# A change to a kernel

A Trainium2 kernel in Tile for eight cores. Each change is traced through the code before it is run; then its result is given, and at the end why.

## The inputs

From the reference program:

~~~python
kernel_name = 'mk_seq_preln_d1_jaxref_r8_a8c573'
_drawn_inputs = setup_float32
def setup_float32(seed: int=0):
    np.random.seed(seed)
    _w = jnp.asarray
    def _L0_attn_setup():
        import jax, jax.numpy as jnp
        import numpy as np
        B, T, E, H = (2, 256, 128, 16)
        D = E // H
        key = jax.random.key(0)
        k = jax.random.split(key, 6)
        return {'x': jax.random.normal(k[0], (B, T, E), dtype=jnp.float32), 'w_att_val': jax.random.normal(k[1], (H, D, D), dtype=jnp.float32) * (6.0 / D) ** 0.5, 'wv_w': jax.random.normal(k[2], (E, E), dtype=jnp.float32) * E ** (-0.5), 'wv_b': jnp.zeros((E,), dtype=jnp.float32), 'out_w': jax.random.normal(k[3], (E, E), dtype=jnp.float32) * E ** (-0.5), 'out_b': jnp.zeros((E,), dtype=jnp.float32)}
    _L0_attn_in = _L0_attn_setup()
    def _L0_ffn_setup():
        import jax, jax.numpy as jnp
        import numpy as np
        B, T, C, E, K, CAP, H = (8, 256, 128, 8, 2, 512, 512)
        key = jax.random.key(0)
        ks = jax.random.split(key, 6)
        s = 0.02
        return {'x': jax.random.normal(ks[0], (B, T, C), jnp.float32), 'rw1': s * jax.random.normal(ks[1], (C, H), jnp.float32), 'rb1': jnp.zeros((H,), jnp.float32), 'rw2': s * jax.random.normal(ks[2], (H, E), jnp.float32), 'rb2': jnp.zeros((E,), jnp.float32), 'ew1': s * jax.random.normal(ks[3], (E, C, H), jnp.float32), 'eb1': jnp.zeros((E, H), jnp.float32), 'ew2': s * jax.random.normal(ks[4], (E, H, C), jnp.float32), 'eb2': jnp.zeros((E, C), jnp.float32)}
    _L0_ffn_in = _L0_ffn_setup()
    _d = {'L0_attn_x': _L0_attn_in['x'], 'L0_attn_w_att_val': _L0_attn_in['w_att_val'], 'L0_attn_wv_w': _L0_attn_in['wv_w'], 'L0_attn_wv_b': _L0_attn_in['wv_b'], 'L0_attn_out_w': _L0_attn_in['out_w'], 'L0_attn_out_b': _L0_attn_in['out_b'], 'L0_ffn_rw1': _L0_ffn_in['rw1'], 'L0_ffn_rb1': _L0_ffn_in['rb1'], 'L0_ffn_rw2': _L0_ffn_in['rw2'], 'L0_ffn_rb2': _L0_ffn_in['rb2'], 'L0_ffn_ew1': _L0_ffn_in['ew1'], 'L0_ffn_eb1': _L0_ffn_in['eb1'], 'L0_ffn_ew2': _L0_ffn_in['ew2'], 'L0_ffn_eb2': _L0_ffn_in['eb2']}
    _x0 = _d['L0_attn_x']
    _d['L0_attn_x'] = jax.random.normal(jax.random.fold_in(jax.random.key(0), 1), (8, 512, 128), dtype=_x0.dtype)
    del _x0
    return _d
def setup_float32(seed=0):
    import zlib
    import numpy as np
    out = dict(_drawn_inputs(seed))
    spreads = {'L0_attn_wv_b': (0.0, 0.1),
     'L0_attn_out_b': (0.0, 0.1),
     'L0_ffn_rb1': (0.0, 0.1),
     'L0_ffn_rb2': (0.0, 0.1),
     'L0_ffn_eb1': (0.0, 0.757),
     'L0_ffn_eb2': (0.0, 0.1)}
    factors = {'L0_ffn_ew1': 2.693}
    for name, (base, spread) in spreads.items():
        noise = np.random.default_rng([zlib.crc32(name.encode()), seed]).standard_normal(out[name].shape)
        drawn = base * np.exp(spread * noise) if base else spread * noise
        out[name] = jnp.asarray(drawn.astype(out[name].dtype))
    for name, factor in factors.items():
        out[name] = (out[name] * factor).astype(out[name].dtype)
    return out
def setup_inputs():
    return {k: jnp.asarray(v).astype(jnp.bfloat16) for k, v in setup_float32(0).items()}
~~~

## The kernel

This version passes the check below.

~~~python
import numpy as np
import ml_dtypes
import concourse.bass as bass
import concourse.tile as tile
from concourse import mybir
from concourse.replica_groups import get_dma_mask_from_physical
from concourse.libnrt import CoreAddress, logical_to_physical_core_id
BF = mybir.dt.bfloat16
F32 = mybir.dt.float32
AF = mybir.ActivationFunctionType
OP = mybir.AluOpType
PSUM = bass.MemoryType.PSUM
def input_shard_spec():
    return {"L0_attn_x": (("core_a", "core_b", "hbm"), None, None)}
def kernel(tc, ins, outs):
    nc = tc.nc
    out = outs[0]
    x_d = ins["L0_attn_x"]
    NCH, NH, D, E, NE, HID = 4, 16, 8, 128, 8, 512
    cmat = np.zeros((128, 256), np.float32)
    cmat[:, 0:128] = np.eye(128)
    cmat[:, 128:256] = np.triu(np.ones((128, 128)), 1)
    cmat_d = nc.inline_tensor(cmat.astype(ml_dtypes.bfloat16), name="cmat")
    rk = np.zeros((8, 8, 128), np.float32)
    for p in range(8):
        rk[p, :p, :] = 1.0
    rk_d = nc.inline_tensor(rk, name="rankmask")
    with (
        tc.tile_pool(name="const", bufs=1) as cp,
        tc.tile_pool(name="pp", bufs=3) as pp,
        tc.tile_pool(name="wk", bufs=2) as wk,
        tc.tile_pool(name="sc", bufs=2, space=PSUM) as scp,
        tc.tile_pool(name="zp", bufs=2, space=PSUM) as zp,
        tc.tile_pool(name="mp", bufs=1, space=PSUM) as mp,
        tc.tile_pool(name="op", bufs=1, space=PSUM) as op_,
    ):
        xt = cp.tile([128, NCH, E], BF, name="xt")
        nc.sync.dma_start(out=xt[:], in_=x_d.rearrange("b (p c) e -> p (b c) e", c=NCH))
        cm = cp.tile([128, 256], BF, name="cm")
        nc.sync.dma_start(out=cm[:], in_=cmat_d[:])
        ident, tri = cm[:, 0:128], cm[:, 128:256]
        wbd = cp.tile([128, 4, 128], BF, name="wbd")
        nc.gpsimd.memset(wbd[:], 0.0)
        watt = ins["L0_attn_w_att_val"].rearrange("(g j) d e -> j d g e", j=4)
        for j in range(4):
            nc.sync.dma_start(out=wbd[32 * j:32 * j + 8, :, 32 * j:32 * j + 8], in_=watt[j])
        wvn = cp.tile([128, 128], BF, name="wvn")
        nc.sync.dma_start(out=wvn[:], in_=ins["L0_attn_wv_w"][:, :])
        won = cp.tile([128, 128], BF, name="won")
        nc.sync.dma_start(out=won[:], in_=ins["L0_attn_out_w"][:, :])
        wvb = cp.tile([128, 1], BF, name="wvb")
        nc.sync.dma_start(out=wvb[:], in_=ins["L0_attn_wv_b"].rearrange("(p o) -> p o", o=1))
        rows = cp.tile([1, 128 + 8], BF, name="rows")
        nc.sync.dma_start(out=rows[:, 0:128], in_=ins["L0_attn_out_b"].rearrange("(o e) -> o e", o=1))
        nc.sync.dma_start(out=rows[:, 128:136], in_=ins["L0_ffn_rb2"].rearrange("(o e) -> o e", o=1))
        outb, rb2 = rows[:, 0:128], rows[:, 128:136]
        wraw = cp.tile([128, 9, HID], BF, name="wraw")
        wlast = cp.tile([128, 9, HID], BF, name="wlast")
        w1 = cp.tile([128, 9, HID], BF, name="w1")
        w2 = cp.tile([128, NE, 4, E], BF, name="w2")
        rw2 = cp.tile([128, 4, NE], BF, name="rw2")
        b2b = cp.tile([128, NE, E], BF, name="b2b")
        rw1_d, ew1_d = ins["L0_ffn_rw1"], ins["L0_ffn_ew1"]
        nc.gpsimd.dma_start(out=wraw[:, 0, :], in_=rw1_d[:, :])
        nc.gpsimd.dma_start(out=wlast[:, 0, :], in_=rw1_d[127:128, :].broadcast_to([128, HID]))
        nc.gpsimd.dma_start(out=wraw[:, 1:9, :], in_=ew1_d.rearrange("e c h -> c e h"))
        nc.gpsimd.dma_start(
            out=wlast[:, 1:9, :],
            in_=ew1_d[:, 127:128, :].rearrange("e c h -> c e h").broadcast_to([128, NE, HID]),
        )
        nc.gpsimd.dma_start(out=rw2[:], in_=ins["L0_ffn_rw2"].rearrange("(j p) e -> p j e", p=128))
        nc.gpsimd.dma_start(out=w2[:], in_=ins["L0_ffn_ew2"].rearrange("e (j p) c -> p e j c", p=128))
        nc.gpsimd.dma_start(
            out=b2b[:],
            in_=ins["L0_ffn_eb2"].rearrange("(o e) c -> o e c", o=1).broadcast_to([128, NE, E]),
        )
        pid = nc.sync.partition_id()
        rmask = cp.tile([8, 128], F32, name="rmask")
        nc.sync.dma_start(out=rmask[:], in_=rk_d[bass.ds(pid, 1)].rearrange("o r m -> (o r) m"))
        cnt_sb = cp.tile([1, 8], F32, name="cnt_sb")
        cnt_all = cp.tile([8, 8], F32, name="cnt_all")
        mine = cp.tile([128, NCH, E], BF, name="mine")
        fin = cp.tile([128, 8, NCH * E], BF, name="fin")
        nc.vector.memset(fin[:].bitcast(mybir.dt.uint32), 0)
        ones_row = cp.tile([1, 128], BF, name="ones_row")
        nc.vector.memset(ones_row[:], 1.0)
        ones_col = cp.tile([128, 1], BF, name="ones_col")
        nc.vector.memset(ones_col[:], 1.0)
        eps = cp.tile([128, 1], F32, name="eps")
        nc.vector.memset(eps[:], 1e-5)
        groups = [list(range(8))]
        with tc.collective(replica_groups=groups, sems=2, shared_outs=[cnt_all[:], fin[:]]) as cc:
            s_cnt, s_fin = cc.sems
            xpad = cp.tile([128, NCH, NH, 32], BF, name="xpad")
            nc.gpsimd.memset(xpad[:].bitcast(mybir.dt.uint32), 0)
            nc.gpsimd.memset(xpad[:, :, :, 8:9], 1.0)
            st = wk.tile([128, NCH, 6], F32, name="st")
            mv = wk.tile([128, NCH, 2], F32, name="mv")
            for c in range(NCH):
                nc.vector.bn_stats(out=st[:, c, :], in_=xt[:, c, :])
            for c in range(NCH):
                nc.vector.bn_aggr(out=mv[:, c, :], in_=st[:, c, :])
            lnv = wk.tile([128, NCH], F32, name="lnv")
            rstd = wk.tile([128, NCH], F32, name="rstd")
            nc.scalar.preload_act_table_set("natural_log_exp_and_others")
            nc.scalar.activation(lnv[:], mv[:, :, 1], AF.Ln, bias=eps[:])
            nc.scalar.activation(rstd[:], lnv[:], AF.Exp, scale=-0.5)
            for c in range(NCH):
                nc.vector.tensor_scalar(
                    out=xpad[:, c, :, 0:8],
                    in0=xt[:, c, :].rearrange("p (h d) -> p h d", d=8),
                    scalar1=mv[:, c, 0:1], scalar2=rstd[:, c:c + 1],
                    op0=OP.subtract, op1=OP.mult,
                )
            xg = cp.tile([128, 4, 512], BF, name="xg")
            xw = cp.tile([128, 4, 512], BF, name="xw")
            scale = 1.0 / float(np.sqrt(8.0))
            def make_group(g):
                t = zp.tile([128, 512], BF, name="z")
                for c in range(NCH):
                    nc.tensor.transpose(t[:, 128 * c:128 * c + 128], xpad[:, c, 4 * g:4 * g + 4, :], ident)
                nc.vector.tensor_copy(out=xg[:, g, :], in_=t[:])
                t2 = zp.tile([128, 512], F32, name="z")
                nc.tensor.matmul(t2[:], lhsT=wbd[:, g, :], rhs=xg[:, g, :], start=True, stop=True)
                if g == 0:
                    nc.scalar.activation(xw[:, g, :], t2[:], AF.Copy, scale=scale)
                else:
                    nc.vector.tensor_scalar(out=xw[:, g, :], in0=t2[:], scalar1=scale, scalar2=None, op0=OP.mult)
            wvT = cp.tile([128, 128], BF, name="wvT")
            woT = cp.tile([128, 128], BF, name="woT")
            xT = cp.tile([128, 512], BF, name="xT")
            vaug = cp.tile([128, NCH, NH, 9], BF, name="vaug")
            xres = cp.tile([128, NCH, E], F32, name="xres")
            nc.gpsimd.memset(vaug[:, :, :, 8:9], 1.0)
            make_group(0)
            t = zp.tile([128, 256], BF, name="z")
            nc.tensor.transpose(t[:, 0:128], wvn[:], ident)
            nc.tensor.transpose(t[:, 128:256], won[:], ident)
            nc.vector.tensor_copy(out=wvT[:], in_=t[:, 0:128])
            nc.vector.tensor_copy(out=woT[:], in_=t[:, 128:256])
            t = zp.tile([128, 512], BF, name="z")
            xn = cp.tile([128, NCH, 128], BF, name="xn")
            nc.gpsimd.tensor_copy(out=xn[:].rearrange("p c (h d) -> p (c h) d", d=8), in_=xpad[:, :, :, 0:8].rearrange("p c h d -> p (c h) d"))
            for c in range(NCH):
                nc.tensor.transpose(t[:, 128 * c:128 * c + 128], xn[:, c, :], ident)
            nc.vector.tensor_copy(out=xT[:], in_=t[:])
            t = zp.tile([128, NCH, NH, 8], F32, name="z")
            for c in range(NCH):
                nc.tensor.matmul(t[:, c, :, :], lhsT=xT[:, 128 * c:128 * c + 128], rhs=wvT[:], start=True, stop=True)
            nc.vector.tensor_copy(out=vaug[:, :, :, 0:8], in_=t[:])
            for g in range(1, 4):
                make_group(g)
            t = zp.tile([128, 128], F32, name="z")
            nc.tensor.matmul(t[:], lhsT=wvb[:].broadcast_to([128, 128]), rhs=woT[:], start=True, stop=False)
            nc.tensor.matmul(t[:], lhsT=ones_row[:], rhs=outb, start=False, stop=True)
            cb = cp.tile([128, 128], F32, name="cb")
            nc.vector.tensor_copy(out=cb[:], in_=t[:])
            for c in range(NCH):
                nc.gpsimd.tensor_tensor(out=xres[:, c, :], in0=xt[:, c, :], in1=cb[:], op=OP.add)
            for i in range(9):
                nc.gpsimd.tensor_tensor(out=w1[:, i, :], in0=wraw[:, i, :], in1=wlast[:, i, :], op=OP.subtract)
            nc.gpsimd.dma_start(out=w1[127:128, 0, :], in_=ins["L0_ffn_rb1"].rearrange("(o h) -> o h", o=1))
            nc.gpsimd.dma_start(out=w1[127:128, 1:9, :], in_=ins["L0_ffn_eb1"].rearrange("(o e) h -> o e h", o=1))
            x1 = cp.tile([128, NCH, E], F32, name="x1")
            x2T = cp.tile([128, NCH, 128], BF, name="x2T")
            yall = cp.tile([128, NCH, NE, E], BF, name="yall")
            mask = cp.tile([128, NCH, NE], BF, name="mask")
            gate = cp.tile([128, NCH, NE], F32, name="gate")
            x2 = [cp.tile([128, 128], BF, name=f"x2_{i}") for i in range(2)]
            for i in range(2):
                nc.gpsimd.memset(x2[i][:, 127:128], 1.0)
            ops_ = {}
            def scores(c, u):
                g, q = divmod(u, 2)
                ps = scp.tile([128, 2, 4, 128], F32, name="s")
                for s in range(4):
                    for jj in range(2):
                        r0 = 32 * (2 * q + jj)
                        nc.tensor.matmul(
                            ps[:, jj, s, :],
                            lhsT=xg[r0:r0 + 9, g, 128 * s:128 * s + 128],
                            rhs=xw[r0:r0 + 9, g, 128 * c:128 * c + 128],
                            start=True, stop=True,
                        )
                pt = pp.tile([128, 2, 4, 128], BF, name="p")
                nc.scalar.activation(pt[:], ps[:], AF.Exp)
                return pt
            def pv(c, u, pt):
                if u == 0:
                    ops_[c] = op_.tile([128, NH, 9], F32, name="o")
                for jj in range(2):
                    h = 2 * u + jj
                    for s in range(4):
                        nc.tensor.matmul(
                            ops_[c][:, h, :], lhsT=pt[:, jj, s, :], rhs=vaug[:, s, h, :],
                            start=(s == 0), stop=(s == 3),
                        )
            def post(c):
                o = ops_[c]
                rz = wk.tile([128, NH, 1], F32, name="rz")
                nc.vector.reciprocal(out=rz[:], in_=o[:, :, 8:9])
                on = wk.tile([128, NH, 8], BF, name="on")
                nc.vector.tensor_tensor(out=on[:], in0=o[:, :, 0:8], in1=rz[:].broadcast_to([128, NH, 8]), op=OP.mult)
                t = zp.tile([128, 128], BF, name="z")
                nc.tensor.transpose(t[:], on[:].rearrange("p h d -> p (h d)"), ident)
                oT = wk.tile([128, 128], BF, name="oT")
                nc.vector.tensor_copy(out=oT[:], in_=t[:])
                t = zp.tile([128, 128], F32, name="z")
                nc.tensor.matmul(t[:], lhsT=oT[:], rhs=woT[:], start=True, stop=True)
                nc.vector.tensor_tensor(out=x1[:, c, :], in0=t[:], in1=xres[:, c, :], op=OP.add)
                st2 = wk.tile([128, 6], F32, name="st2")
                mv2 = wk.tile([128, 2], F32, name="mv2")
                nc.vector.bn_stats(out=st2[:], in_=x1[:, c, :])
                nc.vector.bn_aggr(out=mv2[:], in_=st2[:])
                l2 = wk.tile([128, 1], F32, name="l2")
                r2 = wk.tile([128, 1], F32, name="r2")
                nc.scalar.activation(l2[:], mv2[:, 1:2], AF.Ln, bias=eps[:])
                nc.scalar.activation(r2[:], l2[:], AF.Exp, scale=-0.5)
                xx = x2[c % 2]
                nc.vector.tensor_scalar(
                    out=xx[:, 0:127], in0=x1[:, c, 0:127], scalar1=mv2[:, 0:1], scalar2=r2[:],
                    op0=OP.subtract, op1=OP.mult,
                )
                t = zp.tile([128, 128], BF, name="z")
                nc.tensor.transpose(t[:], xx[:], ident)
                nc.vector.tensor_copy(out=x2T[:, c, :], in_=t[:])
                z = zp.tile([128, 4, 128], F32, name="z")
                for j in range(4):
                    nc.tensor.matmul(z[:, j, :], lhsT=w1[:, 0, 128 * j:128 * j + 128], rhs=x2T[:, c, :], start=True, stop=True)
                hr = wk.tile([128, 4, 128], BF, name="hr")
                nc.vector.tensor_scalar(out=hr[:], in0=z[:], scalar1=0.0, scalar2=None, op0=OP.max)
                lg = zp.tile([128, 8], F32, name="z")
                for j in range(4):
                    nc.tensor.matmul(lg[:], lhsT=hr[:, j, :], rhs=rw2[:, j, :], start=(j == 0), stop=False)
                nc.tensor.matmul(lg[:], lhsT=ones_row[:], rhs=rb2, start=False, stop=True)
                ls = wk.tile([128, 8], F32, name="ls")
                nc.vector.tensor_copy(out=ls[:], in_=lg[:])
                mx = wk.tile([128, 8], F32, name="mx")
                nc.vector.max(out=mx[:], in_=ls[:])
                nc.vector.tensor_scalar(out=mask[:, c, :], in0=ls[:], scalar1=mx[:, 1:2], scalar2=None, op0=OP.is_ge)
                ng = wk.tile([128, 1], F32, name="ng")
                nc.vector.tensor_scalar(out=ng[:], in0=mx[:, 0:1], scalar1=-1.0, scalar2=None, op0=OP.mult)
                ex = wk.tile([128, 8], F32, name="ex")
                nc.scalar.activation(ex[:], ls[:], AF.Exp, bias=ng[:])
                eg = wk.tile([128, 8], F32, name="eg")
                sm = wk.tile([128, 1], F32, name="sm")
                nc.vector.scalar_tensor_tensor(
                    out=eg[:], in0=ls[:], scalar=mx[:, 1:2], in1=ex[:], op0=OP.is_ge, op1=OP.mult, accum_out=sm[:],
                )
                rs = wk.tile([128, 1], F32, name="rs")
                nc.vector.reciprocal(out=rs[:], in_=sm[:])
                nc.vector.tensor_scalar(out=gate[:, c, :], in0=eg[:], scalar1=rs[:], scalar2=None, op0=OP.mult)
            ys = {}
            def ffn(c, e, tail):
                z = zp.tile([128, 4, 128], F32, name="z")
                for j in range(4):
                    nc.tensor.matmul(z[:, j, :], lhsT=w1[:, 1 + e, 128 * j:128 * j + 128], rhs=x2T[:, c, :], start=True, stop=True)
                hh = pp.tile([128, 4, 128], BF, name="h")
                if tail and e % 2 == 0:
                    nc.scalar.activation(hh[:], z[:], AF.Relu)
                else:
                    nc.vector.tensor_scalar(out=hh[:], in0=z[:], scalar1=0.0, scalar2=None, op0=OP.max)
                if e % 4 == 0:
                    ys[c] = mp.tile([128, 4, E], F32, name="m")
                for j in range(4):
                    nc.tensor.matmul(ys[c][:, e % 4, :], lhsT=hh[:, j, :], rhs=w2[:, e, j, :], start=(j == 0), stop=(j == 3))
                if e % 4 == 3:
                    nc.vector.tensor_tensor(out=yall[:, c, e - 3:e + 1, :], in0=ys[c][:], in1=b2b[:, e - 3:e + 1, :], op=OP.add)
            prev = None
            for c in range(NCH):
                for u in range(8):
                    pt = scores(c, u)
                    if prev is not None:
                        pv(*prev)
                        if prev[1] == 7:
                            post(prev[0])
                    prev = (c, u, pt)
                    k = 8 * c + u - 11
                    if 0 <= k:
                        ffn(k // 8, k % 8, False)
            pv(*prev)
            post(3)
            cps = zp.tile([1, 8], F32, name="z")
            for c in range(NCH):
                nc.tensor.matmul(cps[:], lhsT=ones_col[:], rhs=mask[:, c, :], start=(c == 0), stop=(c == 3))
            nc.vector.tensor_copy(out=cnt_sb[:], in_=cps[:])
            inc = cc.remote_dma_broadcast_einops(cnt_all[:], cnt_sb[:], remote_sem=s_cnt, repeat="R p c -> S (R p) c")
            cc.wait_inc(s_cnt, inc, acquire=[cnt_all[:]])
            for k in range(21, 32):
                ffn(k // 8, k % 8, True)
            po = op_.tile([128, NCH, NE], F32, name="o")
            for cq in range(NCH):
                nc.tensor.matmul(
                    po[:], lhsT=tri, rhs=mask[:, cq:cq + 1, :].broadcast_to([128, NCH, NE]), start=(cq == 0), stop=False,
                )
            for cq in range(NCH):
                for c in range(cq + 1, NCH):
                    nc.tensor.matmul(po[:, c, :], lhsT=ident, rhs=mask[:, cq, :], start=False, stop=False)
            for c in range(NCH):
                nc.tensor.matmul(po[:, c, :], lhsT=rmask[:], rhs=cnt_all[:], start=False, stop=(c == 3))
            gk = wk.tile([128, NCH, NE], F32, name="gk")
            nc.vector.scalar_tensor_tensor(out=gk[:], in0=po[:], scalar=512.0, in1=gate[:], op0=OP.is_lt, op1=OP.mult)
            for c in range(NCH):
                acc = wk.tile([128, E], F32, name="acc")
                nc.vector.scalar_tensor_tensor(
                    out=acc[:], in0=yall[:, c, 0, :], scalar=gk[:, c, 0:1], in1=x1[:, c, :], op0=OP.mult, op1=OP.add)
                for e in range(1, NE):
                    last = e == NE - 1
                    nxt = mine[:, c, :] if last else wk.tile([128, E], F32, name="acc")[:]
                    nc.vector.scalar_tensor_tensor(
                        out=nxt, in0=yall[:, c, e, :], scalar=gk[:, c, e:e + 1], in1=acc[:] if e == 1 else cur,
                        op0=OP.mult, op1=OP.add)
                    cur = nxt
            for arm in tc.SwitchCoreId([mybir.EngineType.Pool], n=128):
                r = arm.logical % 8
                if r == 0:
                    total = 0
                    for q in range(1, 8):
                        sender = logical_to_physical_core_id(arm.logical + q, 0)
                        total += bin(get_dma_mask_from_physical(sender, arm.pa.phys)).count("1")
                    cc.wait_inc(s_fin, total, acquire=[fin[:]])
                else:
                    tgt = CoreAddress.from_physical(logical_to_physical_core_id(arm.logical - r, 0))
                    tp = logical_to_physical_core_id(arm.logical - r, 0)
                    cc.remote_dma(
                        fin[:, r, :], mine[:].rearrange("p c e -> p (c e)"), remote_sem=s_fin,
                        pid=tgt.pnc, routing_id=tgt.rid,
                        dma_engine_mask=get_dma_mask_from_physical(arm.pa.phys, tp),
                    )
            ov = out.rearrange("b (p c) e -> p b (c e)", c=NCH)
            nc.sync.dma_start(out=ov[:, 0, :], in_=mine[:].rearrange("p c e -> p (c e)"))
            nc.sync.dma_start(out=ov[:, 1:8, :], in_=fin[:, 1:8, :])
~~~

## The check

Each version is built for the chip and then run in the instruction-level simulator with its race detector on. The run must end, and the outputs must be finite and agree with the reference within bounds. A version can fail by a data race, a semaphore race, a deadlock, NaN or inf, wrong values, a read of memory that it has not written, or a refusal by the build. The simulator fills memory that was never written with NaN and refuses most reads of bytes that still belong to an earlier tile. Tile gives a tile its slot at its first write; tiles of one tag take their slots in the order in which the code first writes them, while other ready work may be reordered; a deadlock over slots is found when the kernel is built.

## Change 1, to the kernel above

~~~diff
--- before.py
+++ after.py
@@ -17,14 +17,17 @@
     out = outs[0]
     x_d = ins["L0_attn_x"]
     NCH, NH, D, E, NE, HID = 4, 16, 8, 128, 8, 512
-    cmat = np.zeros((128, 256), np.float32)
+    cmat = np.zeros((128, 272), np.float32)
     cmat[:, 0:128] = np.eye(128)
     cmat[:, 128:256] = np.triu(np.ones((128, 128)), 1)
+    cmat[np.arange(128), 256 + np.arange(128) // 8] = 1.0
     cmat_d = nc.inline_tensor(cmat.astype(ml_dtypes.bfloat16), name="cmat")
     rk = np.zeros((8, 8, 128), np.float32)
     for p in range(8):
         rk[p, :p, :] = 1.0
     rk_d = nc.inline_tensor(rk, name="rankmask")
+    SCALE = 1.0 / float(np.sqrt(8.0))
+    groups = [list(range(8))]
     with (
         tc.tile_pool(name="const", bufs=1) as cp,
         tc.tile_pool(name="pp", bufs=3) as pp,
@@ -35,65 +38,73 @@
         tc.tile_pool(name="op", bufs=1, space=PSUM) as op_,
     ):
         xt = cp.tile([128, NCH, E], BF, name="xt")
-        nc.sync.dma_start(out=xt[:], in_=x_d.rearrange("b (p c) e -> p (b c) e", c=NCH))
-        cm = cp.tile([128, 256], BF, name="cm")
-        nc.sync.dma_start(out=cm[:], in_=cmat_d[:])
-        ident, tri = cm[:, 0:128], cm[:, 128:256]
-        wbd = cp.tile([128, 4, 128], BF, name="wbd")
-        nc.gpsimd.memset(wbd[:], 0.0)
-        watt = ins["L0_attn_w_att_val"].rearrange("(g j) d e -> j d g e", j=4)
-        for j in range(4):
-            nc.sync.dma_start(out=wbd[32 * j:32 * j + 8, :, 32 * j:32 * j + 8], in_=watt[j])
+        cm = cp.tile([128, 272], BF, name="cm")
+        watt = cp.tile([128, 8], BF, name="watt")
         wvn = cp.tile([128, 128], BF, name="wvn")
-        nc.sync.dma_start(out=wvn[:], in_=ins["L0_attn_wv_w"][:, :])
         won = cp.tile([128, 128], BF, name="won")
-        nc.sync.dma_start(out=won[:], in_=ins["L0_attn_out_w"][:, :])
         wvb = cp.tile([128, 1], BF, name="wvb")
-        nc.sync.dma_start(out=wvb[:], in_=ins["L0_attn_wv_b"].rearrange("(p o) -> p o", o=1))
-        rows = cp.tile([1, 128 + 8], BF, name="rows")
-        nc.sync.dma_start(out=rows[:, 0:128], in_=ins["L0_attn_out_b"].rearrange("(o e) -> o e", o=1))
-        nc.sync.dma_start(out=rows[:, 128:136], in_=ins["L0_ffn_rb2"].rearrange("(o e) -> o e", o=1))
-        outb, rb2 = rows[:, 0:128], rows[:, 128:136]
+        outb = cp.tile([1, 128], BF, name="outb")
+        rb2b = cp.tile([128, NE], BF, name="rb2b")
         wraw = cp.tile([128, 9, HID], BF, name="wraw")
         wlast = cp.tile([128, 9, HID], BF, name="wlast")
         w1 = cp.tile([128, 9, HID], BF, name="w1")
         w2 = cp.tile([128, NE, 4, E], BF, name="w2")
         rw2 = cp.tile([128, 4, NE], BF, name="rw2")
         b2b = cp.tile([128, NE, E], BF, name="b2b")
+        rmask = cp.tile([8, 128], F32, name="rmask")
+        ident, tri, hmask = cm[:, 0:128], cm[:, 128:256], cm[:, 256:272]
         rw1_d, ew1_d = ins["L0_ffn_rw1"], ins["L0_ffn_ew1"]
-        nc.gpsimd.dma_start(out=wraw[:, 0, :], in_=rw1_d[:, :])
-        nc.gpsimd.dma_start(out=wlast[:, 0, :], in_=rw1_d[127:128, :].broadcast_to([128, HID]))
-        nc.gpsimd.dma_start(out=wraw[:, 1:9, :], in_=ew1_d.rearrange("e c h -> c e h"))
-        nc.gpsimd.dma_start(
+        nc.sync.dma_start(out=xt[:], in_=x_d.rearrange("b (p c) e -> p (b c) e", c=NCH))
+        nc.scalar.dma_start(out=cm[:], in_=cmat_d[:])
+        nc.scalar.dma_start(out=watt[:], in_=ins["L0_attn_w_att_val"].rearrange("h d e -> (h d) e"))
+        nc.sync.dma_start(out=wvn[:], in_=ins["L0_attn_wv_w"][:, :])
+        nc.sync.dma_start(out=won[:], in_=ins["L0_attn_out_w"][:, :])
+        nc.sync.dma_start(out=wraw[:, 0, :], in_=rw1_d[:, :])
+        nc.sync.dma_start(out=wlast[:, 0, :], in_=rw1_d[127:128, :].broadcast_to([128, HID]))
+        nc.sync.dma_start(out=wvb[:], in_=ins["L0_attn_wv_b"].rearrange("(p o) -> p o", o=1))
+        nc.sync.dma_start(out=outb[:], in_=ins["L0_attn_out_b"].rearrange("(o e) -> o e", o=1))
+        nc.sync.dma_start(out=wraw[:, 1:9, :], in_=ew1_d.rearrange("e c h -> c e h"))
+        nc.sync.dma_start(
             out=wlast[:, 1:9, :],
             in_=ew1_d[:, 127:128, :].rearrange("e c h -> c e h").broadcast_to([128, NE, HID]),
         )
-        nc.gpsimd.dma_start(out=rw2[:], in_=ins["L0_ffn_rw2"].rearrange("(j p) e -> p j e", p=128))
-        nc.gpsimd.dma_start(out=w2[:], in_=ins["L0_ffn_ew2"].rearrange("e (j p) c -> p e j c", p=128))
-        nc.gpsimd.dma_start(
+        nc.sync.dma_start(out=rw2[:], in_=ins["L0_ffn_rw2"].rearrange("(j p) e -> p j e", p=128))
+        nc.sync.dma_start(
+            out=rb2b[:], in_=ins["L0_ffn_rb2"].rearrange("(o e) -> o e", o=1).broadcast_to([128, NE]))
+        nc.sync.dma_start(out=w2[:], in_=ins["L0_ffn_ew2"].rearrange("e (j p) c -> p e j c", p=128))
+        nc.sync.dma_start(
             out=b2b[:],
             in_=ins["L0_ffn_eb2"].rearrange("(o e) c -> o e c", o=1).broadcast_to([128, NE, E]),
         )
         pid = nc.sync.partition_id()
-        rmask = cp.tile([8, 128], F32, name="rmask")
         nc.sync.dma_start(out=rmask[:], in_=rk_d[bass.ds(pid, 1)].rearrange("o r m -> (o r) m"))
         cnt_sb = cp.tile([1, 8], F32, name="cnt_sb")
         cnt_all = cp.tile([8, 8], F32, name="cnt_all")
         mine = cp.tile([128, NCH, E], BF, name="mine")
         fin = cp.tile([128, 8, NCH * E], BF, name="fin")
-        nc.vector.memset(fin[:].bitcast(mybir.dt.uint32), 0)
         ones_row = cp.tile([1, 128], BF, name="ones_row")
+        ones_col = cp.tile([128, 1], BF, name="ones_col")
+        eps = cp.tile([128, 1], F32, name="eps")
+        vaug = cp.tile([128, NCH, NH, 9], BF, name="vaug")
+        xh = [cp.tile([128, 512], BF, name=f"xh{i}") for i in range(2)]
+        xwd = cp.tile([128, NH, 512], BF, name="xwd")
+        wvh = [cp.tile([128, 128], BF, name=f"wvh{i}") for i in range(2)]
+        half = [slice(0, 64), slice(64, 128)]
+        x2 = [cp.tile([128, 128], BF, name=f"x2_{i}") for i in range(2)]
+        nc.vector.memset(eps[:], 1e-5)
+        for i in range(2):
+            nc.vector.memset(xh[i][half[1 - i], :], 1.0)
+            nc.vector.memset(wvh[i][half[1 - i], :], 0.0)
         nc.vector.memset(ones_row[:], 1.0)
-        ones_col = cp.tile([128, 1], BF, name="ones_col")
         nc.vector.memset(ones_col[:], 1.0)
-        eps = cp.tile([128, 1], F32, name="eps")
-        nc.vector.memset(eps[:], 1e-5)
-        groups = [list(range(8))]
-        with tc.collective(replica_groups=groups, sems=2, shared_outs=[cnt_all[:], fin[:]]) as cc:
+        for i in range(2):
+            nc.gpsimd.memset(xwd[half[1 - i], 8 * i:8 * i + 8, :].bitcast(mybir.dt.uint32), 0)
+        nc.gpsimd.memset(vaug[:, :, :, 8:9], 1.0)
+        for i in range(2):
+            nc.gpsimd.memset(x2[i][:, 127:128], 1.0)
+        nc.scalar.preload_act_table_set("natural_log_exp_and_others")
+        with tc.collective(replica_groups=groups, sems=2, shared_outs=[cnt_all[:], fin[:]]) as cc, tc.manual_schedule():
             s_cnt, s_fin = cc.sems
-            xpad = cp.tile([128, NCH, NH, 32], BF, name="xpad")
-            nc.gpsimd.memset(xpad[:].bitcast(mybir.dt.uint32), 0)
-            nc.gpsimd.memset(xpad[:, :, :, 8:9], 1.0)
             st = wk.tile([128, NCH, 6], F32, name="st")
             mv = wk.tile([128, NCH, 2], F32, name="mv")
             for c in range(NCH):
@@ -102,92 +113,92 @@
                 nc.vector.bn_aggr(out=mv[:, c, :], in_=st[:, c, :])
             lnv = wk.tile([128, NCH], F32, name="lnv")
             rstd = wk.tile([128, NCH], F32, name="rstd")
-            nc.scalar.preload_act_table_set("natural_log_exp_and_others")
             nc.scalar.activation(lnv[:], mv[:, :, 1], AF.Ln, bias=eps[:])
             nc.scalar.activation(rstd[:], lnv[:], AF.Exp, scale=-0.5)
+            wbd = cp.tile([128, NH, 8], BF, name="wbd")
+            nc.vector.tensor_tensor(
+                out=wbd[:], in0=watt[:].unsqueeze(1).broadcast_to([128, NH, 8]),
+                in1=hmask.unsqueeze(2).broadcast_to([128, NH, 8]), op=OP.mult)
+            hmf = cp.tile([128, NH], F32, name="hmf")
+            nc.vector.tensor_copy(out=hmf[:], in_=hmask)
+            xn = cp.tile([128, NCH, E], BF, name="xn")
             for c in range(NCH):
                 nc.vector.tensor_scalar(
-                    out=xpad[:, c, :, 0:8],
-                    in0=xt[:, c, :].rearrange("p (h d) -> p h d", d=8),
-                    scalar1=mv[:, c, 0:1], scalar2=rstd[:, c:c + 1],
+                    out=xn[:, c, :], in0=xt[:, c, :], scalar1=mv[:, c, 0:1], scalar2=rstd[:, c:c + 1],
                     op0=OP.subtract, op1=OP.mult,
                 )
-            xg = cp.tile([128, 4, 512], BF, name="xg")
-            xw = cp.tile([128, 4, 512], BF, name="xw")
-            scale = 1.0 / float(np.sqrt(8.0))
-            def make_group(g):
-                t = zp.tile([128, 512], BF, name="z")
+            t = zp.tile([128, 512], BF, name="z")
+            for c in range(NCH):
+                nc.tensor.transpose(t[:, 128 * c:128 * c + 128], xn[:, c, :], ident)
+            nc.vector.tensor_copy(out=xh[0][half[0], :], in_=t[half[0], :])
+            nc.scalar.activation(xh[1][half[1], :], t[half[1], :], AF.Copy)
+            t = zp.tile([128, 512], F32, name="z")
+            wb2 = wbd[:].rearrange("p h e -> p (h e)")
+            for i in range(2):
+                nc.tensor.matmul(t[half[i], :], lhsT=wb2[:, half[i]], rhs=xh[i][:], start=True, stop=True)
+            xw = cp.tile([128, 512], BF, name="xw")
+            nc.vector.tensor_copy(out=xw[half[0], :], in_=t[half[0], :])
+            nc.scalar.activation(xw[half[1], :], t[half[1], :], AF.Copy)
+            def spread(h):
+                hf = half[h // 8]
+                nc.vector.tensor_scalar(
+                    out=xwd[hf, h, :], in0=xw[hf, :], scalar1=hmf[hf, h:h + 1], scalar2=None, op0=OP.mult)
+            woT = cp.tile([128, 128], BF, name="woT")
+            xres = cp.tile([128, NCH, E], F32, name="xres")
+            cb = cp.tile([128, 128], F32, name="cb")
+            def setup_v():
+                t = zp.tile([128, 256], BF, name="z")
+                nc.tensor.transpose(t[:, 0:128], wvn[:], ident)
+                nc.tensor.transpose(t[:, 128:256], won[:], ident)
+                for i in range(2):
+                    nc.vector.tensor_copy(out=wvh[i][half[i], :], in_=t[half[i], 0:128])
+                nc.vector.tensor_copy(out=woT[:], in_=t[:, 128:256])
+                t = zp.tile([128, NCH, NH, 8], F32, name="z")
                 for c in range(NCH):
-                    nc.tensor.transpose(t[:, 128 * c:128 * c + 128], xpad[:, c, 4 * g:4 * g + 4, :], ident)
-                nc.vector.tensor_copy(out=xg[:, g, :], in_=t[:])
-                t2 = zp.tile([128, 512], F32, name="z")
-                nc.tensor.matmul(t2[:], lhsT=wbd[:, g, :], rhs=xg[:, g, :], start=True, stop=True)
-                if g == 0:
-                    nc.scalar.activation(xw[:, g, :], t2[:], AF.Copy, scale=scale)
-                else:
-                    nc.vector.tensor_scalar(out=xw[:, g, :], in0=t2[:], scalar1=scale, scalar2=None, op0=OP.mult)
-            wvT = cp.tile([128, 128], BF, name="wvT")
-            woT = cp.tile([128, 128], BF, name="woT")
-            xT = cp.tile([128, 512], BF, name="xT")
-            vaug = cp.tile([128, NCH, NH, 9], BF, name="vaug")
-            xres = cp.tile([128, NCH, E], F32, name="xres")
-            nc.gpsimd.memset(vaug[:, :, :, 8:9], 1.0)
-            make_group(0)
-            t = zp.tile([128, 256], BF, name="z")
-            nc.tensor.transpose(t[:, 0:128], wvn[:], ident)
-            nc.tensor.transpose(t[:, 128:256], won[:], ident)
-            nc.vector.tensor_copy(out=wvT[:], in_=t[:, 0:128])
-            nc.vector.tensor_copy(out=woT[:], in_=t[:, 128:256])
-            t = zp.tile([128, 512], BF, name="z")
-            xn = cp.tile([128, NCH, 128], BF, name="xn")
-            nc.gpsimd.tensor_copy(out=xn[:].rearrange("p c (h d) -> p (c h) d", d=8), in_=xpad[:, :, :, 0:8].rearrange("p c h d -> p (c h) d"))
-            for c in range(NCH):
-                nc.tensor.transpose(t[:, 128 * c:128 * c + 128], xn[:, c, :], ident)
-            nc.vector.tensor_copy(out=xT[:], in_=t[:])
-            t = zp.tile([128, NCH, NH, 8], F32, name="z")
-            for c in range(NCH):
-                nc.tensor.matmul(t[:, c, :, :], lhsT=xT[:, 128 * c:128 * c + 128], rhs=wvT[:], start=True, stop=True)
-            nc.vector.tensor_copy(out=vaug[:, :, :, 0:8], in_=t[:])
-            for g in range(1, 4):
-                make_group(g)
-            t = zp.tile([128, 128], F32, name="z")
-            nc.tensor.matmul(t[:], lhsT=wvb[:].broadcast_to([128, 128]), rhs=woT[:], start=True, stop=False)
-            nc.tensor.matmul(t[:], lhsT=ones_row[:], rhs=outb, start=False, stop=True)
-            cb = cp.tile([128, 128], F32, name="cb")
-            nc.vector.tensor_copy(out=cb[:], in_=t[:])
-            for c in range(NCH):
-                nc.gpsimd.tensor_tensor(out=xres[:, c, :], in0=xt[:, c, :], in1=cb[:], op=OP.add)
-            for i in range(9):
-                nc.gpsimd.tensor_tensor(out=w1[:, i, :], in0=wraw[:, i, :], in1=wlast[:, i, :], op=OP.subtract)
-            nc.gpsimd.dma_start(out=w1[127:128, 0, :], in_=ins["L0_ffn_rb1"].rearrange("(o h) -> o h", o=1))
-            nc.gpsimd.dma_start(out=w1[127:128, 1:9, :], in_=ins["L0_ffn_eb1"].rearrange("(o e) h -> o e h", o=1))
+                    for i in range(2):
+                        nc.tensor.matmul(
+                            t[:, c, :, :], lhsT=xh[i][:, 128 * c:128 * c + 128], rhs=wvh[i][:],
+                            start=(i == 0), stop=(i == 1))
+                nc.vector.tensor_copy(out=vaug[:, :, :, 0:8], in_=t[:])
+            def setup_res():
+                t = zp.tile([128, 128], F32, name="z")
+                nc.tensor.matmul(t[:], lhsT=wvb[:].broadcast_to([128, 128]), rhs=woT[:], start=True, stop=False)
+                nc.tensor.matmul(t[:], lhsT=ones_row[:], rhs=outb[:], start=False, stop=True)
+                nc.vector.tensor_copy(out=cb[:], in_=t[:])
+                for c in range(NCH):
+                    nc.gpsimd.tensor_tensor(out=xres[:, c, :], in0=xt[:, c, :], in1=cb[:], op=OP.add)
+            def fold():
+                nc.gpsimd.tensor_tensor(out=w1[:, 0, :], in0=wraw[:, 0, :], in1=wlast[:, 0, :], op=OP.subtract)
+                nc.sync.dma_start(out=w1[127:128, 0, :], in_=ins["L0_ffn_rb1"].rearrange("(o h) -> o h", o=1))
+                for i in range(1, 9):
+                    nc.gpsimd.tensor_tensor(out=w1[:, i, :], in0=wraw[:, i, :], in1=wlast[:, i, :], op=OP.subtract)
+                nc.sync.dma_start(out=w1[127:128, 1:9, :], in_=ins["L0_ffn_eb1"].rearrange("(o e) h -> o e h", o=1))
             x1 = cp.tile([128, NCH, E], F32, name="x1")
             x2T = cp.tile([128, NCH, 128], BF, name="x2T")
             yall = cp.tile([128, NCH, NE, E], BF, name="yall")
             mask = cp.tile([128, NCH, NE], BF, name="mask")
             gate = cp.tile([128, NCH, NE], F32, name="gate")
-            x2 = [cp.tile([128, 128], BF, name=f"x2_{i}") for i in range(2)]
-            for i in range(2):
-                nc.gpsimd.memset(x2[i][:, 127:128], 1.0)
-            ops_ = {}
-            def scores(c, u):
-                g, q = divmod(u, 2)
-                ps = scp.tile([128, 2, 4, 128], F32, name="s")
-                for s in range(4):
-                    for jj in range(2):
-                        r0 = 32 * (2 * q + jj)
+            ops_, pss, pts = {}, {}, {}
+            def scores(k):
+                c, u = divmod(k, 8)
+                ps = pss[k] = scp.tile([128, 2, 4, 128], F32, name="s")
+                for jj in range(2):
+                    h = 2 * u + jj
+                    for s in range(4):
                         nc.tensor.matmul(
                             ps[:, jj, s, :],
-                            lhsT=xg[r0:r0 + 9, g, 128 * s:128 * s + 128],
-                            rhs=xw[r0:r0 + 9, g, 128 * c:128 * c + 128],
+                            lhsT=xh[h // 8][:, 128 * s:128 * s + 128],
+                            rhs=xwd[:, h, 128 * c:128 * c + 128],
                             start=True, stop=True,
                         )
-                pt = pp.tile([128, 2, 4, 128], BF, name="p")
-                nc.scalar.activation(pt[:], ps[:], AF.Exp)
-                return pt
-            def pv(c, u, pt):
+            def expo(k):
+                pt = pts[k] = pp.tile([128, 2, 4, 128], BF, name="p")
+                nc.scalar.activation(pt[:], pss.pop(k)[:], AF.Exp, scale=SCALE)
+            def pv(k):
+                c, u = divmod(k, 8)
                 if u == 0:
                     ops_[c] = op_.tile([128, NH, 9], F32, name="o")
+                pt = pts.pop(k)
                 for jj in range(2):
                     h = 2 * u + jj
                     for s in range(4):
@@ -195,16 +206,18 @@
                             ops_[c][:, h, :], lhsT=pt[:, jj, s, :], rhs=vaug[:, s, h, :],
                             start=(s == 0), stop=(s == 3),
                         )
-            def post(c):
+            def post(c, last):
                 o = ops_[c]
                 rz = wk.tile([128, NH, 1], F32, name="rz")
                 nc.vector.reciprocal(out=rz[:], in_=o[:, :, 8:9])
                 on = wk.tile([128, NH, 8], BF, name="on")
                 nc.vector.tensor_tensor(out=on[:], in0=o[:, :, 0:8], in1=rz[:].broadcast_to([128, NH, 8]), op=OP.mult)
+                yield
                 t = zp.tile([128, 128], BF, name="z")
                 nc.tensor.transpose(t[:], on[:].rearrange("p h d -> p (h d)"), ident)
                 oT = wk.tile([128, 128], BF, name="oT")
                 nc.vector.tensor_copy(out=oT[:], in_=t[:])
+                yield
                 t = zp.tile([128, 128], F32, name="z")
                 nc.tensor.matmul(t[:], lhsT=oT[:], rhs=woT[:], start=True, stop=True)
                 nc.vector.tensor_tensor(out=x1[:, c, :], in0=t[:], in1=xres[:, c, :], op=OP.add)
@@ -212,6 +225,7 @@
                 mv2 = wk.tile([128, 2], F32, name="mv2")
                 nc.vector.bn_stats(out=st2[:], in_=x1[:, c, :])
                 nc.vector.bn_aggr(out=mv2[:], in_=st2[:])
+                yield
                 l2 = wk.tile([128, 1], F32, name="l2")
                 r2 = wk.tile([128, 1], F32, name="r2")
                 nc.scalar.activation(l2[:], mv2[:, 1:2], AF.Ln, bias=eps[:])
@@ -221,27 +235,30 @@
                     out=xx[:, 0:127], in0=x1[:, c, 0:127], scalar1=mv2[:, 0:1], scalar2=r2[:],
                     op0=OP.subtract, op1=OP.mult,
                 )
+                yield
                 t = zp.tile([128, 128], BF, name="z")
                 nc.tensor.transpose(t[:], xx[:], ident)
                 nc.vector.tensor_copy(out=x2T[:, c, :], in_=t[:])
+                yield
                 z = zp.tile([128, 4, 128], F32, name="z")
                 for j in range(4):
                     nc.tensor.matmul(z[:, j, :], lhsT=w1[:, 0, 128 * j:128 * j + 128], rhs=x2T[:, c, :], start=True, stop=True)
                 hr = wk.tile([128, 4, 128], BF, name="hr")
                 nc.vector.tensor_scalar(out=hr[:], in0=z[:], scalar1=0.0, scalar2=None, op0=OP.max)
+                yield
                 lg = zp.tile([128, 8], F32, name="z")
                 for j in range(4):
-                    nc.tensor.matmul(lg[:], lhsT=hr[:, j, :], rhs=rw2[:, j, :], start=(j == 0), stop=False)
-                nc.tensor.matmul(lg[:], lhsT=ones_row[:], rhs=rb2, start=False, stop=True)
+                    nc.tensor.matmul(lg[:], lhsT=hr[:, j, :], rhs=rw2[:, j, :], start=(j == 0), stop=(j == 3))
                 ls = wk.tile([128, 8], F32, name="ls")
-                nc.vector.tensor_copy(out=ls[:], in_=lg[:])
+                nc.vector.tensor_tensor(out=ls[:], in0=lg[:], in1=rb2b[:], op=OP.add)
                 mx = wk.tile([128, 8], F32, name="mx")
                 nc.vector.max(out=mx[:], in_=ls[:])
                 nc.vector.tensor_scalar(out=mask[:, c, :], in0=ls[:], scalar1=mx[:, 1:2], scalar2=None, op0=OP.is_ge)
-                ng = wk.tile([128, 1], F32, name="ng")
-                nc.vector.tensor_scalar(out=ng[:], in0=mx[:, 0:1], scalar1=-1.0, scalar2=None, op0=OP.mult)
+                df = wk.tile([128, 8], F32, name="df")
+                nc.gpsimd.tensor_scalar(out=df[:], in0=ls[:], scalar1=mx[:, 0:1], scalar2=None, op0=OP.subtract)
+                yield
                 ex = wk.tile([128, 8], F32, name="ex")
-                nc.scalar.activation(ex[:], ls[:], AF.Exp, bias=ng[:])
+                nc.scalar.activation(ex[:], df[:], AF.Exp)
                 eg = wk.tile([128, 8], F32, name="eg")
                 sm = wk.tile([128, 1], F32, name="sm")
                 nc.vector.scalar_tensor_tensor(
@@ -249,45 +266,83 @@
                 )
                 rs = wk.tile([128, 1], F32, name="rs")
                 nc.vector.reciprocal(out=rs[:], in_=sm[:])
-                nc.vector.tensor_scalar(out=gate[:, c, :], in0=eg[:], scalar1=rs[:], scalar2=None, op0=OP.mult)
-            ys = {}
-            def ffn(c, e, tail):
+                nc.gpsimd.tensor_scalar(out=gate[:, c, :], in0=eg[:], scalar1=rs[:], scalar2=None, op0=OP.mult)
+            hhs, ys = {}, {}
+            def l1(i, act):
+                c, e = divmod(i, 8)
                 z = zp.tile([128, 4, 128], F32, name="z")
                 for j in range(4):
                     nc.tensor.matmul(z[:, j, :], lhsT=w1[:, 1 + e, 128 * j:128 * j + 128], rhs=x2T[:, c, :], start=True, stop=True)
-                hh = pp.tile([128, 4, 128], BF, name="h")
-                if tail and e % 2 == 0:
+                hh = hhs[i] = pp.tile([128, 4, 128], BF, name="h")
+                if act:
                     nc.scalar.activation(hh[:], z[:], AF.Relu)
                 else:
                     nc.vector.tensor_scalar(out=hh[:], in0=z[:], scalar1=0.0, scalar2=None, op0=OP.max)
+            def l2(i):
+                c, e = divmod(i, 8)
                 if e % 4 == 0:
                     ys[c] = mp.tile([128, 4, E], F32, name="m")
+                hh = hhs.pop(i)
                 for j in range(4):
                     nc.tensor.matmul(ys[c][:, e % 4, :], lhsT=hh[:, j, :], rhs=w2[:, e, j, :], start=(j == 0), stop=(j == 3))
                 if e % 4 == 3:
                     nc.vector.tensor_tensor(out=yall[:, c, e - 3:e + 1, :], in0=ys[c][:], in1=b2b[:, e - 3:e + 1, :], op=OP.add)
-            prev = None
-            for c in range(NCH):
-                for u in range(8):
-                    pt = scores(c, u)
-                    if prev is not None:
-                        pv(*prev)
-                        if prev[1] == 7:
-                            post(prev[0])
-                    prev = (c, u, pt)
-                    k = 8 * c + u - 11
-                    if 0 <= k:
-                        ffn(k // 8, k % 8, False)
-            pv(*prev)
-            post(3)
+            spread(0)
+            spread(1)
+            scores(0)
+            expo(0)
+            spread(2)
+            spread(3)
+            scores(1)
+            setup_v()
+            fold()
+            gen = None
+            nf = 0
+            for k in range(32):
+                if gen is not None:
+                    next(gen, None)
+                if k + 1 < 32:
+                    expo(k + 1)
+                if k + 2 < 32:
+                    if k + 2 < 8:
+                        spread(2 * k + 4)
+                        spread(2 * k + 5)
+                    scores(k + 2)
+                if k == 1:
+                    setup_res()
+                pv(k)
+                if k % 8 == 7:
+                    gen = post(k // 8, k == 31)
+                    next(gen)
+                if k >= 13:
+                    if nf > 0:
+                        l2(nf - 1)
+                    if (nf // 8) * 8 + 13 <= k:
+                        l1(nf, False)
+                        nf += 1
+            done = False
+            while not done:
+                l2(nf - 1)
+                if nf < 24:
+                    l1(nf, nf % 2 == 0)
+                    nf += 1
+                else:
+                    nf += 1
+                    break
+                done = next(gen, "end") == "end"
+            for _ in gen:
+                pass
             cps = zp.tile([1, 8], F32, name="z")
             for c in range(NCH):
                 nc.tensor.matmul(cps[:], lhsT=ones_col[:], rhs=mask[:, c, :], start=(c == 0), stop=(c == 3))
             nc.vector.tensor_copy(out=cnt_sb[:], in_=cps[:])
             inc = cc.remote_dma_broadcast_einops(cnt_all[:], cnt_sb[:], remote_sem=s_cnt, repeat="R p c -> S (R p) c")
             cc.wait_inc(s_cnt, inc, acquire=[cnt_all[:]])
-            for k in range(21, 32):
-                ffn(k // 8, k % 8, True)
+            l1(24, True)
+            for i in range(25, 32):
+                l1(i, i % 2 == 0)
+                l2(i - 1)
+            l2(31)
             po = op_.tile([128, NCH, NE], F32, name="o")
             for cq in range(NCH):
                 nc.tensor.matmul(
~~~

### Trace

1. The diff, hunk by hunk.
   - `cmat` grows to 272 columns, adding a head mask. `SCALE` and `groups` move up.
   - Loads move to the sync and scalar queues. `rb2b` and `outb` replace `rows`, and `watt` becomes a `[128, 8]` tile.
   - `nc.vector.memset(fin[:].bitcast(mybir.dt.uint32), 0)` goes. The tiles `xh`, `xwd` and `wvh` arrive with half-partition memsets.
   - `tc.manual_schedule()` joins the collective.
   - `xpad`, `xg` and `make_group` go. `wbd` becomes a `[128, NH, 8]` tile, and `hmf`, `spread`, `setup_v`, `setup_res` and `fold` arrive.
   - `scores` contracts 128 rows, and `expo` applies `SCALE`.
   - `post` becomes a generator. The gate subtraction `df` and the gate product move to Pool.
   - `ffn` splits into `l1` and `l2`, and the main loop is rewritten.
   - The count broadcast, `po`, the final sums, the core switch and both output DMAs are unchanged.

2. Does `wbd` give the same projection? `watt` row p = 8h+d is multiplied by `hmask[p, h']`, which is 1 where p//8 = h'. So `wb2[p, 8h'+e]` is nonzero only for p//8 = h'. Columns 0:64 meet nonzero weights only on rows 0..63, where `xh[0]` holds real data; its rows 64..127 are ones times zero. For i=1 the halves swap. The outputs land on PSUM partitions 0..63 and 64..127 of one bank. The Trainium skill (PSUM page) makes `first_mm` clear bits only in the quadrants written, so the second start does not hurt the first half. Vector and Scalar then read different quadrants of that bank, which do not collide. This is sound.

3. Are all rows of `xwd` written before `scores`? For head h, `spread(h)` writes its own half, masked to the eight rows of that head. The other half is zeroed by `xwd[half[1 - i], 8 * i:8 * i + 8, :]`: i=0 covers rows 64..127 of heads 0..7, and i=1 covers rows 0..63 of heads 8..15. Heads 0..3 are spread before `scores(1)`. At k=0 heads 4 and 5 precede `scores(2)`; at k=5 heads 14 and 15 precede `scores(7)`. Later chunks reuse them. The ones in `xh` meet zeros, so the score is x·Wx, and `SCALE` enters at the exponential. The old row of ones met a zero row of `xw`, so no term is lost.

4. V path: `wvh[i]` has the transposed weight in its half and zeros in the other. The two accumulating matmuls per chunk run consecutively in one region with start at i=0 and stop at i=1. The vaug ones column is memset before. The values match.

5. PSUM space and slots under fixed order. `s` is 4 KiB, two banks, times 2 slots = 4 banks; `z` takes 2, `m` 1, `o` 1, total 8. Can `s` deadlock? `scores(k+2)` takes the slot of k, and `expo(k)` was issued a trip earlier. `o`: `pv(8)` first writes the slot at k=8, while `post(0)` issued its reciprocal and product at k=7 in `next(gen)`. Tag `p` with 3 slots holds at most k and k+1 live. No cycle is found.

6. Generator trips. Segment 1 runs at k=7, segment 5 (`x2T`) at k=11, segment 7 (mask) at k=13, segment 8 (gate) at k=14. `l1(0)` runs at k=13, after `x2T`. Middle: `l1(8)` needs 8+13=21; `x2T` chunk 1 is written at k=19. At k=31, `l2(17)` and `l1(18)` leave nf=19. The tail loop runs `l2(18)`, `l1(19)`, segment 2, and so on to `l2(22)`, `l1(23)`, segment 6; then `l2(23)` and the break. `for _ in gen` runs segments 7 and 8, so mask and gate are complete before `cps`. Then `l1(24)`, and 25..31 each paired with `l2(i-1)`, then `l2(31)`. Every i is used once. The local `l2` tile inside `post` does not shadow the outer function outside that scope.

7. Tag `m`: `l2` with e%4=0 opens a new tile only after the preceding e%4=3 issued the addition into `yall`. Tag `h` has 3 slots and at most two live. Both close.

8. Weights. `fold` on Pool subtracts and then sync overwrites row 127; the tile dependency orders that write after the subtraction. Sync waiting on Pool is harmless, since all the loads Pool needs are earlier on sync. `setup_res` puts `xres` after the fold on Pool; its first reader is segment 3 at k=9. No Pool operand is in PSUM: `df`, `gate`, `cb` and `xt` are SBUF tiles. `rb2b` is broadcast to all partitions and added to PSUM by Vector with one PSUM input, which is allowed.

9. Who writes `fin` now? The memset is removed, and no other local write to `fin` replaces it. Root core, r=0: seven senders write `fin[:, r, :]` for r=1..7, and `cc.wait_inc(s_fin, total, acquire=[fin[:]])` precedes the read. Slice 0 is neither sent nor read, so the root is covered.

10. Other cores, r=1..7: their switch arm runs only `cc.remote_dma(fin[:, r, :], ...)` with `pid=tgt.pnc`, targeting the group's core 0. Their own `fin` receives nothing. Yet after the switch, outside any arm, every core executes `nc.sync.dma_start(out=ov[:, 1:8, :], in_=fin[:, 1:8, :])`. On core 3, for instance, that reads 7 × 512 bf16 columns, 7168 bytes on each of 128 partitions. Before the change the zeros were there; now nothing wrote them.

11. Could something else fill them? `shared_outs=[cnt_all[:], fin[:]]` names the tile as a remote destination; the printed lines show no data written by it. `cnt_all` had no memset before, but it is filled on every core by the broadcast and waited for, so its case does not vouch for `fin`. The simulator fills unwritten memory with NaN, and the check lists a read of it among the ways to fail. Whether the comparison looks only at core 0's result is not printed; the read itself happens on seven cores either way.

12. Weighing. The scheduling, the half-partition algebra and the slots close. The fault left is the read of `fin[:, 1:8, :]` on cores 1..7, certain on every schedule, because no wait or write stands before it there. The forecast is a read of never-written memory, which could also be reported as NaN. The remaining doubt is that the simulator may tolerate copying such bytes on cores whose output is not compared.

Verdict before the run: it reads memory that it has not written, or goes out of bounds (chance of passing: 20 in 100).

### Result

The version read memory that it had not written, or went out of bounds.

~~~text
concourse.bass_interp.WorkerFailure: Worker process crashed during simulation: 2 (exit code 1), 3 (exit code 1), 4 (exit code 1), 5 (exit code 1), 6 (exit code 1), 7 (exit code 1)
Worker 2 raised RuntimeError: Attempt to read data for sbuf tensor fin_151 (id: 24) accessed memory that's uninitialized
(The other workers' errors are in this exception's `raised`, and on stderr.)
~~~

## Trying a fix

Steps 9 and 10 of the trace found it: workers 2 to 7 fail on `fin_151`, the tile that the last output DMA reads and the change stopped zeroing. A repair must write `fin` locally before the collective opens, so that zeros cannot overwrite rows arriving at the root.

~~~diff
--- before.py
+++ after.py
@@ -98,4 +98,5 @@
         nc.vector.memset(ones_row[:], 1.0)
         nc.vector.memset(ones_col[:], 1.0)
+        nc.vector.memset(fin[:].bitcast(mybir.dt.uint32), 0)
         for i in range(2):
             nc.gpsimd.memset(xwd[half[1 - i], 8 * i:8 * i + 8, :].bitcast(mybir.dt.uint32), 0)
~~~

The memset fills every byte that `ov[:, 1:8, :]` reads on the cores that receive nothing, and it precedes the collective as in the passing kernel. It adds no tile, so no space total changes. The final DMA stands behind `mine` in the sync queue, so the fixed order seems to have run nearly to its end. What remains is a value error or a race that the crash hid. Chance of passing: 87 in 100.

The patched version passed the check.

The patched version passed, in the simulator and not on a chip. The patch cures the undefined read and gives up one deletion of the change. Two claims need correcting. For "workers 2 to 7 fail on `fin_151`": only worker 2's error is printed with that name. For "must write `fin` locally before the collective opens": the arms with r from 1 to 7 could write their own `fin`, where nothing arrives.

## Why change 1 failed

The deciding rule is that a `dma_start`'s read of never-written SBUF bytes fails; it comes from the check's text and from the message. Before the change, the vector memset of `fin` on every core protected the unconditional store after the core switch. The zeros carry no result, since no peer sends rows to cores 1 to 7.

On a chip (not run) those cores would copy leftover SBUF bytes to their own `out`, and core 0's blocks would not change. The passing zeros are not results either, so only the checker is likely to object.

The trace in hindsight. The forecast was right. Step 9 found the removed memset and cleared the root core, and step 10 decided the case. One clause is false: step 12 says that no wait stands before the read on cores 1 to 7. A read of `fin` after the switch waits for the largest total that any arm announced, and the join pads the other arms up to it, so that wait passes there without any bytes arriving. The verdict stands, because no write stands before the read. The result settles step 12's two doubts: the copy on non-root cores is not tolerated, and it is reported as uninitialized memory rather than NaN. Which cores' outputs are compared, left open in step 11, stays unprinted. The patched version passed with the schedule, the half-partition algebra and the slots of the change as they were, and no second fault showed.

To carry over. When a change removes the memset of a tile that remote sends fill on one core only, check whether the other cores still run an unconditional read of that tile after the core switch.
